# A change to a kernel

A Trainium2 kernel in Tile for eight cores. Each change is traced through the code before it is run; then its result is given, and at the end why.

## The inputs

From the reference program:

~~~python
kernel_name = 'mk_seq_postln_d1_jaxref_r8_ee2948'
_drawn_inputs = setup_float32
def setup_float32(seed: int=0):
    np.random.seed(seed)
    _w = jnp.asarray
    def _L0_attn_setup():
        import jax, jax.numpy as jnp
        import numpy as np
        D_MODEL = 128
        N_HEADS = 16
        SEQ_LEN = 256
        BATCH = 4
        D_HEAD = D_MODEL // N_HEADS
        key = jax.random.key(0)
        ks = jax.random.split(key, 5)
        s = 1.0 / np.sqrt(D_MODEL)
        x = jax.random.normal(ks[0], (BATCH, SEQ_LEN, D_MODEL), dtype=jnp.float32)
        W_qkv = jax.random.uniform(ks[1], (3 * D_MODEL, D_MODEL), jnp.float32, -s, s)
        b_qkv = jax.random.uniform(ks[2], (3 * D_MODEL,), jnp.float32, -s, s)
        W_o = jax.random.uniform(ks[3], (D_MODEL, D_MODEL), jnp.float32, -s, s)
        b_o = jax.random.uniform(ks[4], (D_MODEL,), jnp.float32, -s, s)
        return {'x': x, 'W_qkv': W_qkv, 'b_qkv': b_qkv, 'W_o': W_o, 'b_o': b_o}
    _L0_attn_in = _L0_attn_setup()
    def _L0_ffn_setup():
        import jax, jax.numpy as jnp
        import numpy as np
        B, T, D = (2, 256, 128)
        DCD = 512
        RET = 128
        NEXP = 512
        NKEYS = 64
        H = 4
        KPH = 8
        key = jax.random.key(0)
        ks = jax.random.split(key, 10)
        s = lambda k, shape, scale: jax.random.normal(k, shape, jnp.float32) * scale
        return {'hidden_states': jax.random.normal(ks[0], (B, T, D), jnp.float32), 'Wg': s(ks[1], (D, DCD), 0.02), 'bg': jnp.zeros((DCD,), jnp.float32), 'Wu': s(ks[2], (D, DCD), 0.02), 'bu': jnp.zeros((DCD,), jnp.float32), 'Wd': s(ks[3], (DCD, D), 0.02), 'bd': jnp.zeros((D,), jnp.float32), 'Wq': s(ks[4], (D, RET * H), 0.02), 'keys': s(ks[5], (H, NKEYS, 2, RET // 2), 0.02), 'down_embed': s(ks[6], (NEXP, D), 0.02), 'up_embed': s(ks[7], (NEXP, D), 0.02)}
    _L0_ffn_in = _L0_ffn_setup()
    _d = {'L0_attn_x': _L0_attn_in['x'], 'L0_attn_W_qkv': _L0_attn_in['W_qkv'], 'L0_attn_b_qkv': _L0_attn_in['b_qkv'], 'L0_attn_W_o': _L0_attn_in['W_o'], 'L0_attn_b_o': _L0_attn_in['b_o'], 'L0_ffn_Wg': _L0_ffn_in['Wg'], 'L0_ffn_bg': _L0_ffn_in['bg'], 'L0_ffn_Wu': _L0_ffn_in['Wu'], 'L0_ffn_bu': _L0_ffn_in['bu'], 'L0_ffn_Wd': _L0_ffn_in['Wd'], 'L0_ffn_bd': _L0_ffn_in['bd'], 'L0_ffn_Wq': _L0_ffn_in['Wq'], 'L0_ffn_keys': _L0_ffn_in['keys'], 'L0_ffn_down_embed': _L0_ffn_in['down_embed'], 'L0_ffn_up_embed': _L0_ffn_in['up_embed']}
    _x0 = _d['L0_attn_x']
    _d['L0_attn_x'] = jax.random.normal(jax.random.fold_in(jax.random.key(0), 1), (4, 1024, 128), dtype=_x0.dtype)
    del _x0
    return _d
def setup_float32(seed=0):
    import zlib
    import numpy as np
    out = dict(_drawn_inputs(seed))
    spreads = {'L0_ffn_bg': (0.0, 0.8), 'L0_ffn_bu': (0.0, 0.8), 'L0_ffn_bd': (0.0, 0.1)}
    factors = {'L0_ffn_Wg': 4.416,
     'L0_ffn_Wu': 4.35,
     'L0_ffn_Wd': 3.949,
     'L0_ffn_Wq': 8.0,
     'L0_ffn_keys': 8.0,
     'L0_ffn_down_embed': 7.049,
     'L0_ffn_up_embed': 7.42}
    for name, (base, spread) in spreads.items():
        noise = np.random.default_rng([zlib.crc32(name.encode()), seed]).standard_normal(out[name].shape)
        drawn = base * np.exp(spread * noise) if base else spread * noise
        out[name] = jnp.asarray(drawn.astype(out[name].dtype))
    for name, factor in factors.items():
        out[name] = (out[name] * factor).astype(out[name].dtype)
    return out
def setup_inputs():
    return {k: jnp.asarray(v).astype(jnp.bfloat16) for k, v in setup_float32(0).items()}
~~~

## The kernel

This version passes the check below.

~~~python
import ml_dtypes
import numpy as np
from concourse import bass, mybir
from concourse.replica_groups import get_cc_xor_peer_info
ACT = mybir.ActivationFunctionType
ALU = mybir.AluOpType
AX = mybir.AxisListType
ENG = mybir.EngineType
BF = mybir.dt.bfloat16
F32 = mybir.dt.float32
I32 = mybir.dt.int32
NEG = -1.0e30
EPS = 1e-5
SAFE = 50.0
RT8 = float(1.0 / np.sqrt(8.0))
def input_shard_spec():
    return {"L0_attn_x": (("core_a", "core_b"), None, None)}
def kernel(tc, ins, outs):
    nc = tc.nc
    x = ins["L0_attn_x"]
    out = outs[0]
    bf = ml_dtypes.bfloat16
    k_ = np.arange(128)[:, None]
    i_ = np.arange(64)[None, :]
    q_ = np.arange(128)[:, None]
    c_ = np.arange(256)[None, :]
    eye_d = nc.inline_tensor(np.eye(128, dtype=bf), name="eye_c")
    cmask = np.stack(
        [
            np.concatenate([np.where(k_ <= 2 * i_ + hf, 0.0, NEG), np.where(c_ <= 2 * q_ + hf, 0.0, NEG)], axis=1)
            for hf in (0, 1)
        ]
    ).astype(bf)
    cmask_d = nc.inline_tensor(cmask, name="cmask_c")
    p_ = np.arange(128)[:, None]
    fc = np.concatenate(
        [
            ((p_ % 32) // 8 == np.arange(4)[None, :]),
            (p_ // 8 == np.arange(16)[None, :]),
            (p_ == np.arange(16)[None, :]),
        ],
        axis=1,
    ).astype(np.float32)
    fc_d = nc.inline_tensor(fc, name="fc_c")
    with (
        tc.sbuf_pool(name="const", bufs=1) as cp,
        tc.sbuf_pool(name="work", bufs=2) as wp,
        tc.sbuf_pool(name="pp", bufs=4) as pp,
        tc.sbuf_pool(name="psl", bufs=2) as psl,
        tc.psum_pool(name="ps_s", bufs=2) as ps_s,
        tc.psum_pool(name="ps_o", bufs=1) as ps_o,
        tc.psum_pool(name="ps_m", bufs=3) as ps_m,
    ):
        half_sp = nc.sync.partition_id() & 1
        half_pe = nc.tensor.partition_id() & 1
        half_pool = nc.gpsimd.partition_id() & 1
        def mm(shape, dt=F32):
            t = ps_m.tile([128, 512], F32, name="mm", tag="mm")
            v = t[:] if dt == F32 else t[:].bitcast(dt)
            return v[: shape[0], : shape[1]]
        ident = cp.tile([128, 128], BF, name="ident")
        wqkv = cp.tile([128, 3, 128], BF, name="wqkv")
        xn = cp.tile([128, 4, 2, 128], BF, name="xn")
        cm = cp.tile([128, 320], BF, name="cm")
        fct = cp.tile([128, 36], F32, name="fct")
        bqkv = cp.tile([128, 3], BF, name="bqkv")
        rows = cp.tile([128, 1280], BF, name="rows")
        va = cp.tile([128, 8, 16, 9], BF, name="va")
        pz = [cp.tile([128, 16, 128], BF, name=f"pz{t}") for t in range(2)]
        ones = cp.tile([128, 128], BF, name="ones")
        mhalf = cp.tile([128, 1], F32, name="mhalf")
        warm = cp.tile([128, 1], F32, name="warm")
        xr = x[0].rearrange("(c p two) d -> p c two d", two=2, p=128)
        nc.sync.dma_start(out=xn[:, 0:1], in_=xr[:, 0:1])
        nc.scalar.dma_start(out=ident[:], in_=eye_d[:, :])
        nc.scalar.dma_start(out=wqkv[:], in_=ins["L0_attn_W_qkv"][:, :].rearrange("(a p) d -> p a d", p=128))
        with nc.allow_non_contiguous_dma(reason="bias columns"):
            nc.sync.dma_start(out=bqkv[:], in_=ins["L0_attn_b_qkv"][:].rearrange("(a p) -> p a", p=128))
        nc.sync.dma_start(out=fct[:], in_=fc_d[:, :])
        nc.sync.dma_start(out=cm[:, 0:64], in_=cmask_d[bass.ds(half_sp, 1), :, 0:64].rearrange("o p d -> (o p) d"))
        nc.sync.dma_start(out=xn[:, 1:4], in_=xr[:, 1:4])
        jm = fct[:, 0:4]
        hm = fct[:, 4:20]
        r16 = fct[:, 20:36]
        wqm = cp.tile([128, 576], BF, name="wqm")
        nc.vector.memset(wqm[:].bitcast(F32), 0.0)
        nc.vector.memset(mhalf[:], -0.5)
        nc.scalar.activation(warm[:], mhalf[:], ACT.Exp)
        nc.gpsimd.memset(va[:, :, :, 8], 1.0)
        nc.gpsimd.memset(pz[0][:, :, 0:64], 0.0)
        nc.gpsimd.memset(rows[:].bitcast(F32), 0.0)
        nc.gpsimd.memset(ones[:], 1.0)
        nc.gpsimd.memset(pz[1][:, :, 0:64], 0.0)
        wo = cp.tile([128, 128], BF, name="wo")
        nc.sync.dma_start(out=wo[:], in_=ins["L0_attn_W_o"][:, :])
        wq = cp.tile([128, 4, 2, 64], BF, name="wq")
        for p in range(2):
            nc.sync.dma_start(
                out=wq[:, :, p, :], in_=ins["L0_ffn_Wq"][:, p * 256 : (p + 1) * 256].rearrange("d (h n) -> d h n", h=4)
            )
        keys = cp.tile([128, 2, 128], BF, name="keys")
        nc.sync.dma_start(
            out=keys[:],
            in_=ins["L0_ffn_keys"][:, :, :, :].rearrange("h k p n -> (h k) (p n)").rearrange("(a q) n -> q a n", q=128),
        )
        de = cp.tile([128, 4, 128], BF, name="de")
        nc.sync.dma_start(out=de[:], in_=ins["L0_ffn_down_embed"][:, :].rearrange("(c p) d -> p c d", p=128))
        nc.sync.dma_start(out=rows[0:1, 1152:1280], in_=ins["L0_attn_b_o"][None, :])
        wg = cp.tile([128, 512], BF, name="wg")
        nc.sync.dma_start(out=wg[:], in_=ins["L0_ffn_Wg"][:, :])
        nc.sync.dma_start(out=rows[0:1, 0:512], in_=ins["L0_ffn_bg"][None, :])
        wu = cp.tile([128, 512], BF, name="wu")
        nc.sync.dma_start(out=wu[:], in_=ins["L0_ffn_Wu"][:, :])
        nc.sync.dma_start(out=rows[0:1, 512:1024], in_=ins["L0_ffn_bu"][None, :])
        wd = cp.tile([128, 4, 128], BF, name="wd")
        nc.sync.dma_start(out=wd[:], in_=ins["L0_ffn_Wd"][:, :].rearrange("(c p) d -> p c d", p=128))
        ue = cp.tile([128, 4, 128], BF, name="ue")
        nc.sync.dma_start(out=ue[:], in_=ins["L0_ffn_up_embed"][:, :].rearrange("(c p) d -> p c d", p=128))
        nc.sync.dma_start(out=rows[0:1, 1024:1152], in_=ins["L0_ffn_bd"][None, :])
        nc.sync.dma_start(out=cm[:, 64:320], in_=cmask_d[bass.ds(half_sp, 1), :, 64:320].rearrange("o p d -> (o p) d"))
        wT = cp.tile([128, 256], BF, name="wT")
        wqT1 = cp.tile([128, 128], BF, name="wqT1")
        bqf = cp.tile([128, 3], F32, name="bqf")
        bqm = cp.tile([128, 4], F32, name="bqm")
        xT = cp.tile([128, 1024], BF, name="xT")
        qT = cp.tile([128, 512], BF, name="qT")
        kT = cp.tile([128, 1024], BF, name="kT")
        qm = cp.tile([128, 4, 512], BF, name="qm")
        xq = cp.tile([128, 4, 128], BF, name="xq")
        def transpose_x(c):
            px = mm([128, 256], BF)
            for e in range(2):
                nc.tensor.transpose(px[:, e * 128 : (e + 1) * 128], xn[:, c, e, :], ident[:])
            nc.scalar.copy(
                xT[:, c * 256 : (c + 1) * 256].rearrange("d (p e) -> d p e", e=2),
                px.rearrange("d (e p) -> d p e", e=2),
            )
        def my_tokens(c, n):
            v = xT[:, c * 256 : (c + n) * 256].rearrange("d (i two) -> d i two", two=2)
            return v[:, :, bass.ds(half_pe, 1)].rearrange("d i o -> d (i o)")
        def project_k(c):
            cs = slice(c * 256, (c + 1) * 256)
            pk = mm([128, 256])
            nc.tensor.matmul(pk, lhsT=wT[:, 0:128], rhs=xT[:, cs], start=True, stop=True)
            nc.scalar.activation(kT[:, cs], pk, ACT.Identity, bias=bqf[:, 1:2])
        def project_q(c):
            pq = mm([128, 512])
            for j in range(4):
                nc.tensor.matmul(
                    pq[:, j * 128 : (j + 1) * 128],
                    lhsT=wqm[:, j * 136 : j * 136 + 128],
                    rhs=my_tokens(c, 1),
                    start=True,
                    stop=True,
                )
            nc.vector.tensor_tensor(
                qm[:, :, c * 128 : (c + 1) * 128],
                pq.rearrange("p (j q) -> p j q", j=4),
                bqm[:, :, None].to_broadcast([128, 4, 128]),
                op=ALU.add,
            )
        def project_v(c):
            pv = mm([128, 256])
            for a in range(2):
                cs = slice(c * 256 + a * 128, c * 256 + (a + 1) * 128)
                nc.tensor.matmul(
                    pv[:, a * 128 : (a + 1) * 128], lhsT=xT[:, cs], rhs=wT[:, 128:256], start=True, stop=True
                )
            nc.vector.tensor_copy(
                va[:, 2 * c : 2 * (c + 1), :, 0:8], pv.rearrange("p (a h d) -> p a h d", h=16, d=8)
            )
        def first_block():
            transpose_x(0)
            pw = mm([128, 384], BF)
            for a in range(3):
                nc.tensor.transpose(pw[:, a * 128 : (a + 1) * 128], wqkv[:, a, :], ident[:])
            nc.vector.tensor_copy(
                wqm[:].rearrange("x (j r) -> x j r", r=144)[:, :, 0:128].rearrange("x j (g k) -> x j g k", k=32)[:, :, :, 0:8],
                pw[:, 0:128].rearrange("x (g j k) -> x j g k", j=4, k=8),
            )
            nc.vector.tensor_copy(wT[:], pw[:, 128:384])
            nc.vector.tensor_copy(wqT1[:], pw[:, 0:128])
            nc.vector.tensor_copy(bqf[:], bqkv[:])
            nc.vector.tensor_tensor(bqm[:], jm, bqf[:, 0:1].to_broadcast([128, 4]), op=ALU.mult)
            project_q(0)
            project_k(0)
        def more_blocks():
            project_v(0)
            yield
            for c in range(1, 4):
                transpose_x(c)
                yield
                project_k(c)
                yield
                project_q(c)
                yield
                project_v(c)
                yield
        nc.gpsimd.tensor_copy(xq[:], xn[:, :, bass.ds(half_pool, 1), :].rearrange("p c o d -> p (c o) d"))
        onslow = cp.tile([128, 4, 128], BF, name="onslow")
        restm = cp.tile([128, 128], BF, name="restm")
        o_tiles = {}
        def scores(t, kt, hh, negm=None):
            s = ps_s.tile([128, 2, 512], F32, name="s", tag="s")
            diag, diag2 = kt == 2 * t, kt == 2 * t + 1
            more = negm is not None
            for b in range(2):
                g = 2 * hh + b
                lo = t * 128 + (64 if diag2 else 0)
                w = 64 if diag2 else 128
                nc.tensor.matmul(
                    s[:, b, 0 : 4 * w].rearrange("p (j q) -> p j q", j=4),
                    lhsT=kT[32 * g : 32 * g + 32, kt * 128 : (kt + 1) * 128],
                    rhs=qm[32 * g : 32 * g + 32, :, lo : lo + w],
                    start=True,
                    stop=not (diag or diag2 or more),
                    skip_group_check=True,
                )
            for b in range(2):
                g = 2 * hh + b
                w = 64 if diag2 else 128
                sv = s[:, b, 0 : 4 * w].rearrange("p (j q) -> p j q", j=4)
                if more:
                    nc.tensor.matmul(
                        sv,
                        lhsT=ones[:],
                        rhs=negm[:, 4 * g : 4 * g + 4, 128 - w : 128],
                        start=False,
                        stop=not (diag or diag2),
                        skip_group_check=True,
                    )
                if diag or diag2:
                    nc.tensor.matmul(
                        sv[:, :, 0:64],
                        lhsT=ident[:],
                        rhs=cm[:, None, 0:64].to_broadcast([128, 4, 64]),
                        start=False,
                        stop=True,
                        skip_group_check=True,
                    )
            if diag2:
                p = pz[t % 2][:, 8 * hh : 8 * hh + 8, :]
                nc.scalar.activation(
                    p[:, :, 64:128].rearrange("p (b j) q -> p b j q", b=2),
                    s[:, :, 0:256].rearrange("p b (j q) -> p b j q", j=4),
                    ACT.Exp,
                    scale=RT8,
                )
            else:
                pt_ = (psl if more else pp).tile([128, 8, 128], BF, name="p", tag="p")
                p = pt_[:]
                nc.scalar.activation(p.rearrange("p h q -> p (h q)"), s[:].rearrange("p b q -> p (b q)"), ACT.Exp, scale=RT8)
            return p
        def values(t, kt, hh, p):
            if kt == 0 and hh == 0:
                o_tiles[t] = ps_o.tile([128, 16, 9], F32, name="o_ps")
            o_ps = o_tiles[t]
            for h in range(8):
                nc.tensor.matmul(
                    o_ps[:, hh * 8 + h, :],
                    lhsT=p[:, h, :],
                    rhs=va[:, kt, hh * 8 + h, :],
                    start=kt == 0 and hh == 0 and h == 0,
                    stop=kt == 2 * t + 1 and hh == 1 and h == 7,
                    skip_group_check=True,
                )
        def normalise(t, on):
            o_ps = o_tiles[t]
            rec = wp.tile([128, 16], F32, name="rec")
            nc.vector.reciprocal(rec[:], o_ps[:, :, 8])
            nc.vector.tensor_tensor(
                on.rearrange("p (h d) -> p h d", h=16),
                o_ps[:, :, 0:8],
                rec[:, :, None].to_broadcast([128, 16, 8]),
                op=ALU.mult,
            )
        sqq = cp.tile([128, 12, 128], BF, name="sqq")
        hmb = cp.tile([128, 16], BF, name="hmb")
        nq = cp.tile([128, 2, 16], BF, name="nq")
        n2 = cp.tile([16, 2], F32, name="n2")
        n3 = cp.tile([16, 1], F32, name="n3")
        good = cp.tile([128, 1], BF, name="good")
        bad = cp.tile([128, 1], I32, name="bad")
        def bound():
            pq = mm([128, 512])
            nc.tensor.matmul(pq, lhsT=wqT1[:], rhs=my_tokens(0, 4), start=True, stop=True)
            nc.vector.tensor_scalar(qT[:], pq, bqf[:, 0:1], None, op0=ALU.add)
            nc.gpsimd.tensor_tensor(sqq[:, 0:4].rearrange("p a b -> p (a b)"), qT[:], qT[:], op=ALU.mult)
            nc.gpsimd.tensor_tensor(sqq[:, 4:12].rearrange("p a b -> p (a b)"), kT[:], kT[:], op=ALU.mult)
            yield
            yield
            yield
            yield
            pn2 = mm([128, 192])
            for a in range(12):
                nc.tensor.matmul(pn2[:, a * 16 : (a + 1) * 16], lhsT=sqq[:, a, :], rhs=hmb[:], start=True, stop=True)
            nc.vector.tensor_reduce(
                nq[:, 0], pn2[:, 0:64].rearrange("p (a h) -> p h a", h=16), axis=AX.X, op=ALU.max
            )
            nc.vector.tensor_reduce(
                nq[:, 1], pn2[:, 64:192].rearrange("p (a h) -> p h a", h=16), axis=AX.X, op=ALU.max
            )
            yield
            pn3 = mm([16, 256], BF)
            for a in range(2):
                nc.tensor.transpose(pn3[:, a * 128 : (a + 1) * 128], nq[:, a], ident[:])
            nc.vector.tensor_reduce(n2[:], pn3.rearrange("p (a t) -> p a t", a=2), axis=AX.X, op=ALU.max)
            nc.vector.tensor_tensor(n3[:], n2[:, 0:1], n2[:, 1:2], op=ALU.mult)
            nc.vector.tensor_scalar(good[0:16], n3[:], 8.0 * SAFE * SAFE, None, op0=ALU.is_le)
            yield
            pgd = mm([128, 1])
            nc.tensor.matmul(pgd, lhsT=ones[:], rhs=good[:], start=True, stop=True)
            nc.vector.tensor_scalar(bad[:], pgd, 15.5, None, op0=ALU.is_lt)
            yield
        def slow_attention():
            for t in range(4):
                nk = 256 * (t + 1)
                m2 = wp.tile([128, 2, 16], F32, name="m2")
                for h in range(16):
                    g, j = h // 4, h % 4
                    for c in range(0, nk, 512):
                        n = min(512, nk - c)
                        s = ps_s.tile([128, 2, 512], F32, name="s", tag="s")
                        last = c + n == nk
                        nc.tensor.matmul(
                            s[:, 0, 0:n],
                            lhsT=qm[32 * g : 32 * g + 32, j, t * 128 : (t + 1) * 128],
                            rhs=kT[32 * g : 32 * g + 32, c : c + n],
                            start=True,
                            stop=not last,
                            skip_group_check=True,
                        )
                        if last:
                            nc.tensor.matmul(
                                s[:, 0, n - 256 : n],
                                lhsT=ident[:],
                                rhs=cm[:, 64:320],
                                start=False,
                                stop=True,
                                skip_group_check=True,
                            )
                        nc.vector.tensor_reduce(m2[:, c // 512, h : h + 1], s[:, 0, 0:n], axis=AX.X, op=ALU.max)
                nm = wp.tile([128, 16], BF, name="nm")
                if nk > 512:
                    nc.vector.tensor_tensor(m2[:, 0, :], m2[:, 0, :], m2[:, 1, :], op=ALU.max)
                nc.vector.tensor_scalar(nm[:], m2[:, 0, :], -1.0, None, op0=ALU.mult)
                pn = mm([16, 128], BF)
                nc.tensor.transpose(pn, nm[:], ident[:])
                negm = wp.tile([128, 16, 128], BF, name="negm")
                nc.vector.memset(negm[:].rearrange("p a b -> p (a b)").bitcast(F32), 0.0)
                for h in range(16):
                    nc.vector.tensor_scalar(negm[0:16, h, :], pn, r16[0:16, h : h + 1], None, op0=ALU.mult)
                for kt in range(2 * t + 2):
                    for hh in range(2):
                        values(t, kt, hh, scores(t, kt, hh, negm))
                normalise(t, onslow[:, t, :])
        woT = cp.tile([128, 128], BF, name="woT")
        wqT = cp.tile([128, 4, 128], BF, name="wqT")
        kbd = cp.tile([128, 4, 2, 64], BF, name="kbd")
        wsim = cp.tile([128, 4, 2, 64], BF, name="wsim")
        deT = cp.tile([128, 512], BF, name="deT")
        wdh = cp.tile([128, 4, 128], BF, name="wdh")
        ueh = cp.tile([128, 4, 128], BF, name="ueh")
        every = cp.tile([128, 4, 8, 128], BF, name="every")
        def weights():
            p1 = mm([128, 128], BF)
            nc.tensor.transpose(p1, wo[:], ident[:])
            nc.vector.tensor_copy(woT[:], p1)
            yield
            pb = mm([1, 128])
            nc.tensor.matmul(pb, lhsT=bqkv[:, 2:3], rhs=woT[:], start=True, stop=True)
            nc.vector.tensor_tensor(rows[0:1, 1152:1280], pb, rows[0:1, 1152:1280], op=ALU.add)
            yield
            p1 = mm([128, 512], BF)
            for h in range(4):
                nc.tensor.transpose(
                    p1[:, h * 128 : (h + 1) * 128], wq[:, h].rearrange("d p n -> d (p n)"), ident[:]
                )
            nc.vector.tensor_copy(wqT[:], p1.rearrange("p (a b) -> p a b", a=4))
            yield
            p1 = mm([128, 256], BF)
            for a in range(2):
                nc.tensor.transpose(p1[:, a * 128 : (a + 1) * 128], keys[:, a, :], ident[:])
            for p in range(2):
                nc.vector.tensor_copy(
                    kbd[64 * p : 64 * p + 64, :, p, :],
                    p1[64 * p : 64 * p + 64, :].rearrange("n (h k) -> n h k", h=4),
                )
            yield
            p1 = mm([128, 512])
            for h in range(4):
                nc.tensor.matmul(
                    p1[:, h * 128 : (h + 1) * 128],
                    lhsT=wqT[:, h, :],
                    rhs=kbd[:, h, :, :].rearrange("n p k -> n (p k)"),
                    start=True,
                    stop=True,
                )
            nc.vector.tensor_copy(wsim[:].rearrange("p a b c -> p (a b c)"), p1)
            yield
            p1 = mm([128, 512], BF)
            for c in range(4):
                nc.tensor.transpose(p1[:, c * 128 : (c + 1) * 128], de[:, c, :], ident[:])
            nc.vector.tensor_copy(deT[:], p1)
            yield
        def ln_stats(r):
            st = wp.tile([128, 6], F32, name="st")
            nc.vector.bn_stats(st[:], r)
            mv = wp.tile([128, 2], F32, name="mv")
            nc.vector.bn_aggr(mv[:], st[:])
            ve = wp.tile([128, 1], F32, name="ve")
            nc.vector.tensor_scalar(ve[:], mv[:, 1:2], EPS, None, op0=ALU.add)
            rs = wp.tile([128, 1], F32, name="rs")
            nc.gpsimd.tensor_tensor(rs[:], ve[:], mhalf[:], op=ALU.pow)
            return mv, rs
        def ln_apply(r, o, mv, rs):
            nc.vector.tensor_scalar(o, r, mv[:, 0:1], rs[:], op0=ALU.subtract, op1=ALU.mult)
        def ffn(t, on):
            tail = t == 3
            nc.vector.copy_predicated(on, bad[:].to_broadcast([128, 128]), onslow[:, t, :])
            p1 = mm([128, 128], BF)
            nc.tensor.transpose(p1, on, ident[:])
            oT = wp.tile([128, 128], BF, name="oT")
            nc.vector.tensor_copy(oT[:], p1)
            yield
            p2 = mm([128, 128])
            nc.tensor.matmul(p2, lhsT=ones[:], rhs=rows[:, 1152:1280], start=True, stop=False)
            nc.tensor.matmul(p2, lhsT=ident[:], rhs=xq[:, t, :], start=False, stop=False)
            nc.tensor.matmul(p2, lhsT=oT[:], rhs=woT[:], start=False, stop=True)
            mv, rs = ln_stats(p2)
            yield
            hb = wp.tile([128, 128], BF, name="hb")
            ln_apply(p2, hb[:], mv, rs)
            yield
            p1 = mm([128, 128], BF)
            nc.tensor.transpose(p1, hb[:], ident[:])
            hT = wp.tile([128, 128], BF, name="hT")
            nc.vector.tensor_copy(hT[:], p1)
            yield
            p1 = mm([128, 512])
            nc.tensor.matmul(p1, lhsT=hT[:], rhs=wsim[:].rearrange("p a b c -> p (a b c)"), start=True, stop=True)
            sim = wp.tile([128, 4, 2, 64], F32, name="sim")
            nc.scalar.copy(sim[:].rearrange("p a b c -> p (a b c)"), p1)
            mx = wp.tile([128, 4, 2, 8], F32, name="mx")
            for h in range(4):
                for p in range(2):
                    nc.vector.max(mx[:, h, p, :], sim[:, h, p, :])
            z = wp.tile([128, 4, 88], F32, name="z")
            e = wp.tile([128, 4, 88], F32, name="e")
            nc.gpsimd.tensor_tensor(
                z[:, :, 24:88], sim[:, :, 1, :], mx[:, :, 1, 0:1].to_broadcast([128, 4, 64]), op=ALU.subtract
            )
            nc.gpsimd.tensor_tensor(
                z[:, :, 0:8], sim[:, :, 0, 0:8], mx[:, :, 0, 0:1].to_broadcast([128, 4, 8]), op=ALU.subtract
            )
            nc.vector.tensor_tensor(
                z[:, :, 8:24].rearrange("p h (a k) -> p h a k", a=2),
                mx[:],
                mx[:, :, :, 0:1].to_broadcast([128, 4, 2, 8]),
                op=ALU.subtract,
            )
            if not tail:
                yield
            pg = mm([128, 512])
            for c in range(4):
                cs = slice(c * 128, (c + 1) * 128)
                nc.tensor.matmul(pg[:, cs], lhsT=rows[:, cs], rhs=ones[:], start=True, stop=False)
                nc.tensor.matmul(pg[:, cs], lhsT=wg[:, cs], rhs=hT[:], start=False, stop=True)
            tg = wp.tile([128, 512], BF, name="tg")
            nc.scalar.activation(tg[:], pg, ACT.Tanh, scale=0.5)
            ag = wp.tile([128, 512], BF, name="ag")
            nc.vector.scalar_tensor_tensor(ag[:], in0=tg[:], scalar=1.0, in1=pg, op0=ALU.add, op1=ALU.mult)
            if not tail:
                yield
            nc.scalar.activation(e[:], z[:], ACT.Exp)
            pr = wp.tile([128, 4, 8, 8], F32, name="pr")
            nc.vector.tensor_tensor(
                pr[:],
                e[:, :, 8:16, None].to_broadcast([128, 4, 8, 8]),
                e[:, :, None, 16:24].to_broadcast([128, 4, 8, 8]),
                op=ALU.mult,
            )
            top = wp.tile([128, 4, 8], F32, name="top")
            for h in range(4):
                nc.vector.max(top[:, h, :], pr[:, h, :, :])
            ee = wp.tile([128, 4, 8, 64], F32, name="ee")
            for h in range(3 if tail else 4):
                nc.gpsimd.tensor_tensor(
                    ee[:, h],
                    e[:, h, 0:8, None].to_broadcast([128, 8, 64]),
                    e[:, h, None, 24:88].to_broadcast([128, 8, 64]),
                    op=ALU.mult,
                )
            if tail:
                for i in range(8):
                    nc.scalar.activation(ee[:, 3, i, :], e[:, 3, 24:88], ACT.Copy, scale=e[:, 3, i : i + 1])
            zs = wp.tile([128, 4], F32, name="zs")
            nc.vector.tensor_reduce(zs[:], top[:], axis=AX.X, op=ALU.add)
            rz = wp.tile([128, 4], F32, name="rz")
            nc.vector.reciprocal(rz[:], zs[:])
            if not tail:
                yield
            pu = mm([128, 512])
            for c in range(4):
                cs = slice(c * 128, (c + 1) * 128)
                nc.tensor.matmul(
                    pu[:, cs], lhsT=rows[:, 512 + c * 128 : 512 + (c + 1) * 128], rhs=ones[:], start=True, stop=False
                )
                nc.tensor.matmul(pu[:, cs], lhsT=wu[:, cs], rhs=hT[:], start=False, stop=True)
            au = wp.tile([128, 512], BF, name="au")
            nc.vector.tensor_tensor(au[:], ag[:], pu, op=ALU.mult)
            if not tail:
                yield
            pe = mm([128, 512])
            for c in range(4):
                cs = slice(c * 128, (c + 1) * 128)
                nc.tensor.matmul(pe[:, cs], lhsT=deT[:, cs], rhs=hT[:], start=True, stop=True)
            te = wp.tile([128, 512], BF, name="te")
            nc.scalar.activation(te[:], pe, ACT.Tanh, scale=0.5)
            ph = wp.tile([128, 4, 512], BF, name="ph")
            sp = wp.tile([128, 4], F32, name="sp")
            def select(h):
                eh = ee[:, h].rearrange("p i j -> p (i j)")
                nc.vector.scalar_tensor_tensor(
                    ph[:, h, :],
                    in0=eh,
                    scalar=top[:, h, 7:8],
                    in1=eh,
                    op0=ALU.is_ge,
                    op1=ALU.mult,
                    accum_out=sp[:, h : h + 1],
                )
            if tail:
                select(0)
                select(1)
            ae = wp.tile([128, 512], BF, name="ae")
            nc.vector.scalar_tensor_tensor(ae[:], in0=te[:], scalar=1.0, in1=pe, op0=ALU.add, op1=ALU.mult)
            if not tail:
                yield
            dg = wp.tile([128, 4, 128], BF, name="dg")
            for h in range(4):
                if tail:
                    nc.scalar.activation(dg[:, h, :], ident[:], ACT.Copy, scale=rz[:, h : h + 1])
                else:
                    nc.vector.tensor_scalar(dg[:, h, :], ident[:], rz[:, h : h + 1], None, op0=ALU.mult)
            if not tail:
                yield
                select(0)
                select(1)
                yield
            select(2)
            select(3)
            st = wp.tile([128, 1], F32, name="st1")
            nc.vector.tensor_tensor(sp[:], sp[:], rz[:], op=ALU.mult)
            nc.vector.tensor_reduce(st[:], sp[:], axis=AX.X, op=ALU.add)
            nc.vector.tensor_scalar(restm[:, 127:128], st[:], -1.0, 4.0, op0=ALU.mult, op1=ALU.add)
            if not tail:
                yield
            pt = mm([128, 512])
            for c in range(4):
                cs = slice(c * 128, (c + 1) * 128)
                for h in range(4):
                    nc.tensor.matmul(
                        pt[:, cs],
                        lhsT=ph[:, h, cs],
                        rhs=dg[:, h, :],
                        start=h == 0,
                        stop=h == 3 and c < 3,
                    )
                if c == 3:
                    nc.tensor.matmul(pt[:, cs], lhsT=restm[:], rhs=ident[:], start=False, stop=True)
            ce = wp.tile([128, 512], BF, name="ce")
            nc.vector.tensor_tensor(ce[:], ae[:], pt, op=ALU.mult)
            if not tail:
                yield
            py = mm([128, 128])
            nc.tensor.matmul(py, lhsT=ones[:], rhs=rows[:, 1024:1152], start=True, stop=False)
            nc.tensor.matmul(py, lhsT=ident[:], rhs=hb[:], start=False, stop=False)
            for c in range(4):
                nc.tensor.matmul(py, lhsT=au[:, c * 128 : (c + 1) * 128], rhs=wdh[:, c, :], start=False, stop=False)
            for c in range(4):
                nc.tensor.matmul(py, lhsT=ce[:, c * 128 : (c + 1) * 128], rhs=ueh[:, c, :], start=False, stop=c == 3)
            mv, rs = ln_stats(py)
            yield
            ln_apply(py, every[:, t, 0, :], mv, rs)
            yield
        def send(t, cc):
            sem = cc.sems[t]
            if t == 0:
                cc.wait_entry_barrier(synchronizes=[every[:, :, 1:8, :]])
            for arm in tc.SwitchCoreId([ENG.Pool], n=128):
                r = arm.logical % 8
                if r == 0:
                    cc.wait_inc(sem, 80, acquire=[every[:, t, 1:8, :]])
                else:
                    peer = get_cc_xor_peer_info(arm.logical, r)
                    cc.remote_dma(
                        every[:, t, r, :],
                        every[:, t, 0, :],
                        remote_sem=sem,
                        pid=peer.peer_pid,
                        routing_id=peer.peer_routing_id,
                        dma_engine_mask=peer.peer_dma_mask,
                    )
            ov = out[:, t * 256 : (t + 1) * 256, :].rearrange("b (p two) d -> p b (two d)", two=2)
            nc.sync.dma_start(out=ov, in_=every[:, t].rearrange("p (b two) d -> p b (two d)", two=2))
        def background():
            yield from more_blocks()
            yield from bound()
            yield from weights()
        with tc.manual_schedule(engines={ENG.PE, ENG.Activation, ENG.DVE}):
            first_block()
            nc.vector.memset(good[:], 0.0)
            nc.gpsimd.tensor_copy(hmb[:], hm)
            nc.gpsimd.memset(kbd[:].rearrange("p a b c -> p (a b c)").bitcast(F32), 0.0)
            nc.gpsimd.memset(onslow[:].rearrange("p a b -> p (a b)").bitcast(F32), 0.0)
            nc.gpsimd.memset(restm[:].bitcast(F32), 0.0)
            nc.gpsimd.tensor_scalar(wdh[:], wd[:], 0.5, 0.0, op0=ALU.mult, op1=ALU.add)
            nc.gpsimd.tensor_scalar(ueh[:], ue[:], 0.5, 0.0, op0=ALU.mult, op1=ALU.add)
            nc.gpsimd.memset(every[:].rearrange("p a b c -> p (a b c)").bitcast(F32), 0.0)
            with tc.collective(replica_groups=[list(range(8))], shared_outs=[every[:]], sems=4) as cc:
                gens = [background()]
                units = [(t, kt, hh) for t in range(4) for kt in range(2 * t + 2) for hh in range(2)]
                pend = []
                ons = {}
                def work(t):
                    yield from ffn(t, ons[t][:])
                    send(t, cc)
                    yield
                def advance():
                    while gens:
                        try:
                            next(gens[0])
                            return
                        except StopIteration:
                            gens.pop(0)
                def flush():
                    u, p = pend.pop(0)
                    values(*u, p)
                    t, kt, hh = u
                    if kt == 2 * t + 1 and hh == 1:
                        on = wp.tile([128, 128], BF, name="on", bufs=3)
                        normalise(t, on[:])
                        ons[t] = on
                        if t == 1:
                            while gens:
                                advance()
                            flag = nc.values_load(
                                bad[0:1, 0:1], engines=(ENG.PE, ENG.Activation, ENG.DVE), min_val=0, max_val=1
                            )
                            with tc.If(flag > 0):
                                slow_attention()
                            gens.append(work(0))
                        if t >= 1:
                            gens.append(work(t))
                for u in units:
                    pend.append((u, scores(*u)))
                    advance()
                    if len(pend) > 2:
                        flush()
                    advance()
                while pend:
                    flush()
                while gens:
                    advance()
~~~

## The check

Each version is built for the chip and then run in the instruction-level simulator with its race detector on. The run must end, and the outputs must be finite and agree with the reference within bounds. A version can fail by a data race, a semaphore race, a deadlock, NaN or inf, wrong values, a read of memory that it has not written, or a refusal by the build. The simulator fills memory that was never written with NaN and refuses most reads of bytes that still belong to an earlier tile. Tile gives a tile its slot at its first write; tiles of one tag take their slots in the order in which the code first writes them, while other ready work may be reordered; a deadlock over slots is found when the kernel is built.

## Change 1, to the kernel above

~~~diff
--- before.py
+++ after.py
@@ -185,8 +185,6 @@
             project_q(0)
             project_k(0)
         def more_blocks():
-            project_v(0)
-            yield
             for c in range(1, 4):
                 transpose_x(c)
                 yield
@@ -415,9 +413,10 @@
             return mv, rs
         def ln_apply(r, o, mv, rs):
             nc.vector.tensor_scalar(o, r, mv[:, 0:1], rs[:], op0=ALU.subtract, op1=ALU.mult)
-        def ffn(t, on):
+        def ffn(t, on, guard):
             tail = t == 3
-            nc.vector.copy_predicated(on, bad[:].to_broadcast([128, 128]), onslow[:, t, :])
+            if guard:
+                nc.vector.copy_predicated(on, bad[:].to_broadcast([128, 128]), onslow[:, t, :])
             p1 = mm([128, 128], BF)
             nc.tensor.transpose(p1, on, ident[:])
             oT = wp.tile([128, 128], BF, name="oT")
@@ -542,7 +541,7 @@
                 if tail:
                     nc.scalar.activation(dg[:, h, :], ident[:], ACT.Copy, scale=rz[:, h : h + 1])
                 else:
-                    nc.vector.tensor_scalar(dg[:, h, :], ident[:], rz[:, h : h + 1], None, op0=ALU.mult)
+                    nc.gpsimd.tensor_scalar(dg[:, h, :], ident[:], rz[:, h : h + 1], 0.0, op0=ALU.mult, op1=ALU.add)
             if not tail:
                 yield
                 select(0)
@@ -604,62 +603,61 @@
                     )
             ov = out[:, t * 256 : (t + 1) * 256, :].rearrange("b (p two) d -> p b (two d)", two=2)
             nc.sync.dma_start(out=ov, in_=every[:, t].rearrange("p (b two) d -> p b (two d)", two=2))
-        def background():
-            yield from more_blocks()
-            yield from bound()
-            yield from weights()
-        with tc.manual_schedule(engines={ENG.PE, ENG.Activation, ENG.DVE}):
-            first_block()
-            nc.vector.memset(good[:], 0.0)
-            nc.gpsimd.tensor_copy(hmb[:], hm)
-            nc.gpsimd.memset(kbd[:].rearrange("p a b c -> p (a b c)").bitcast(F32), 0.0)
-            nc.gpsimd.memset(onslow[:].rearrange("p a b -> p (a b)").bitcast(F32), 0.0)
-            nc.gpsimd.memset(restm[:].bitcast(F32), 0.0)
-            nc.gpsimd.tensor_scalar(wdh[:], wd[:], 0.5, 0.0, op0=ALU.mult, op1=ALU.add)
-            nc.gpsimd.tensor_scalar(ueh[:], ue[:], 0.5, 0.0, op0=ALU.mult, op1=ALU.add)
-            nc.gpsimd.memset(every[:].rearrange("p a b c -> p (a b c)").bitcast(F32), 0.0)
-            with tc.collective(replica_groups=[list(range(8))], shared_outs=[every[:]], sems=4) as cc:
-                gens = [background()]
-                units = [(t, kt, hh) for t in range(4) for kt in range(2 * t + 2) for hh in range(2)]
-                pend = []
-                ons = {}
-                def work(t):
-                    yield from ffn(t, ons[t][:])
+        def run(gen):
+            for _ in gen:
+                pass
+        first_block()
+        nc.vector.memset(good[:], 0.0)
+        nc.gpsimd.tensor_copy(hmb[:], hm)
+        nc.gpsimd.memset(kbd[:].rearrange("p a b c -> p (a b c)").bitcast(F32), 0.0)
+        nc.gpsimd.memset(onslow[:].rearrange("p a b -> p (a b)").bitcast(F32), 0.0)
+        nc.gpsimd.memset(restm[:].bitcast(F32), 0.0)
+        nc.gpsimd.tensor_scalar(wdh[:], wd[:], 0.5, 0.0, op0=ALU.mult, op1=ALU.add)
+        nc.gpsimd.tensor_scalar(ueh[:], ue[:], 0.5, 0.0, op0=ALU.mult, op1=ALU.add)
+        nc.gpsimd.memset(every[:].rearrange("p a b c -> p (a b c)").bitcast(F32), 0.0)
+        with tc.collective(replica_groups=[list(range(8))], shared_outs=[every[:]], sems=4) as cc:
+            units = [(t, kt, hh) for t in range(4) for kt in range(2 * t + 2) for hh in range(2)]
+            pend = []
+            def finish_tile(t):
+                on = wp.tile([128, 128], BF, name="on")
+                normalise(t, on[:])
+                if t < 2:
+                    run(ffn(t, on[:], False))
+                    return
+                if t == 2:
+                    flag = nc.values_load(
+                        bad[0:1, 0:1],
+                        engines=(ENG.PE, ENG.Activation, ENG.DVE, ENG.Pool),
+                        min_val=0,
+                        max_val=1,
+                    )
+                    with tc.If(flag > 0):
+                        slow_attention()
+                        for i in range(2):
+                            run(ffn(i, onslow[:, i, :], False))
+                run(ffn(t, on[:], True))
+                if t == 2:
+                    for i in range(3):
+                        send(i, cc)
+                else:
                     send(t, cc)
-                    yield
-                def advance():
-                    while gens:
-                        try:
-                            next(gens[0])
-                            return
-                        except StopIteration:
-                            gens.pop(0)
-                def flush():
-                    u, p = pend.pop(0)
-                    values(*u, p)
-                    t, kt, hh = u
-                    if kt == 2 * t + 1 and hh == 1:
-                        on = wp.tile([128, 128], BF, name="on", bufs=3)
-                        normalise(t, on[:])
-                        ons[t] = on
-                        if t == 1:
-                            while gens:
-                                advance()
-                            flag = nc.values_load(
-                                bad[0:1, 0:1], engines=(ENG.PE, ENG.Activation, ENG.DVE), min_val=0, max_val=1
-                            )
-                            with tc.If(flag > 0):
-                                slow_attention()
-                            gens.append(work(0))
-                        if t >= 1:
-                            gens.append(work(t))
-                for u in units:
-                    pend.append((u, scores(*u)))
-                    advance()
-                    if len(pend) > 2:
-                        flush()
-                    advance()
-                while pend:
+            def flush():
+                u, p = pend.pop(0)
+                values(*u, p)
+                t, kt, hh = u
+                if kt == 2 * t + 1 and hh == 1:
+                    finish_tile(t)
+            for n, u in enumerate(units):
+                if n == 4:
+                    run(more_blocks())
+                if n == 5:
+                    run(weights())
+                if n == 24:
+                    run(bound())
+                pend.append((u, scores(*u)))
+                if n == 0:
+                    project_v(0)
+                if len(pend) > 2:
                     flush()
-                while gens:
-                    advance()
+            while pend:
+                flush()
~~~

### Trace

1. The hunks in order.
 - `more_blocks` loses `project_v(0)`, which writes `va[:, 0:2]`.
 - `ffn` gains `guard` around `copy_predicated`, which touches `on`, `bad`, `onslow`.
 - For t<3, `dg` moves from DVE to `nc.gpsimd.tensor_scalar` with scalars `rz` and 0.0.
 - `manual_schedule`, `background`, `work`, `advance` go. `run`, `finish_tile` and fixed points n==0, 4, 5, 24 come in.
 - `on` drops from `bufs=3` to the pool's 2.
 - The branch moves to t==2, gains `ENG.Pool`, and now holds two `ffn` calls.
 - Sends 0, 1, 2 happen together after `ffn(2)`; send 3 happens after `ffn(3)`.

2. Unit numbering: t=0 is n 0..3, t=1 is 4..11, t=2 is 12..23, t=3 is 24..39. `flush` runs once `len(pend) > 2`, so step n flushes unit n-2. Tile 0 (unit 3) finishes at n=5, tile 1 (unit 11) at n=13, tile 2 (unit 23) at n=25, tile 3 (unit 39) in the final `while pend`.

3. Is `va` written before `values` reads it? `project_v(0)` runs at n=0 and writes `va[:, 0:2]`. The first `values` is at n=2 with kt=0, and t=0 needs only kt 0 and 1. At n=4 `more_blocks` fills c=1..3 (kT, qm, va) before `scores(1,0,0)`. Units 2 and 3 flush after that with c=0 data. The column of ones comes from `memset(va[:, :, :, 8], 1.0)`. Every read has its writer.

4. Are the `ffn` weights ready at tile 0? `weights()` runs at n=5 before the scores and flush of that step, so `woT`, `wsim`, `deT` and `rows[0:1, 1152:1280]` are written before `ffn(0)`. `wdh`, `ueh`, `restm` and the zeroed `kbd` come from the GpSimd lines before the collective. All are traced earlier in code, so dependencies follow.

5. Is `bad` written before its readers? `bound()` runs at n=24; it needs qT from `my_tokens(0, 4)`, all of kT, `hmb`, and `good` zeroed with rows 0:16 set. `values_load` reads it at n=25. `ffn(0)` and `ffn(1)` ran with guard False and do not read it. Inside the branch the slow results for tiles 0 and 1 go through `ffn(i, onslow[:, i, :], False)`, rewriting `every[:, i, 0, :]` before any send. Tiles 2 and 3 take the guarded copy, and `onslow` was memset first. Both outcomes of the flag therefore give sound data.

6. Does the branch use an engine without the flag? `slow_attention` uses PE, ACT and DVE. `ffn` adds GpSimd (`rs`, `z`, `ee`, now `dg`). The load lists PE, Activation, DVE and Pool. No DMA and no send lies inside it. Covered.

7. Tiles alive across the branch: `on(2)` and the probabilities of units 24 and 25, which are kt=0 and sit in `pp` (4 slots). Slow scores use `psl`, or `pz` for diag2, and neither pending unit is in `pz`. `o_ps` of tile 2 has been read by `normalise`; `o_tiles[3]` made in the branch is replaced at `values(3,0,0)`. The single `ps_o` slot is free both times. No slot cycle appears.

8. Slots elsewhere: `on` with 2 slots has one tile in use at a time, since each `finish_tile` runs its `ffn` to the end. In `ffn`, `p2` is last read by `ln_apply` before the next `mm`; `pg`, `pu`, `pe`, `pt`, `py` each have their reader before two more are claimed, against 3 slots. For `pp`, at most three pending tiles exist against 4. PSUM stays 4 + 1 + 3 = 8 banks. SBUF only shrinks.

9. With `manual_schedule` gone, can PE work reorder and break `has_written`? In `pt`, c=0,h=1 waits on `select(1)`, while c=1,h=0 with start=True is ready earlier. The PSUM page of the Trainium skill says a start clears the whole bank's bits on the written quadrants, so letting c=1,h=0 overtake would lose c=0's sum. The same shape is in `pg` (the bias matmul with `rows` is ready before hT) and in `o_ps`, where only h=0 of kt=0 starts. Tile's tracker works per bank within a tensor and gives two TensorE instructions on one bank their queue order, so such matmuls stay in traced order. The exception for different row tiles needs checking: `scores` uses lhsT at partitions 32g.

10. In `scores`, b=0 and b=1 write different banks of `s`, with g=2hh and 2hh+1. The only mix inside a bank is the K=32 matmul followed by the K=128 mask matmul onto the same bytes. It is the same dependent pair in both versions, writing overlapping addresses in order. Scheduler freedom does not alter that pair.

11. Is the new GpSimd operand legal? `dg` (bf16), `ident` (bf16) and `rz[:, h : h + 1]` (fp32 [128,1]) are all in SBUF, so PSUM is not touched. Mult then add 0.0 gives the same diagonal. The immediate is fp32 beside an fp32 pointer. The op pair matches the `wdh` line, which uses two immediates; the pointer form is what differs, and the Trainium skill does not say that GpSimd refuses it. The writes feed PE in `pt`, with `rz` from DVE, both tracked edges between engines.

12. Sends: `send(0)` holds the entry barrier and is still the first send. Peers write only slots 1:8, and local `ln_apply` writes slot 0 for tiles 0 to 2 before the barrier, touching no remote target. `cc.sems[t]` has one semaphore per t, used once, with target 80 unchanged. Core 0 waits on sem 0, 1, 2 in the order its peers send; the peers wait on nothing from core 0 except the barrier. After a send, `every[:, t, 0, :]` is never rewritten. No cycle and no shared count.

13. `pz[0]` serves t=0 and t=2, and `pz[1]` serves t=1 and t=3. Columns 0:64 stay zero from the memsets, also after slow writes to 64:128. The t=2 diag2 exp comes long after the t=0 values in traced order, and overlap edges hold it.

14. Weighing: no certain fault was found. The riskiest change is free scheduling of the multi-group banks `pt`, `pg` and `o_ps`; same-bank queue order for TensorE closes it. Next is the GpSimd `tensor_scalar` with a pointer scalar, whose operands are all SBUF. The forecast is a pass, with some doubt left for the builder.

Verdict before the run: it passes the check (chance of passing: 80 in 100).

### Result

The version passed the check.

## Why change 1 passed

A near version read memory that it had not written, or went out of bounds:

~~~text
concourse.bass_interp.WorkerFailure: Worker process crashed during simulation: 1 (exit code 1), 2 (exit code 1), 3 (exit code 1), 4 (exit code 1), 5 (exit code 1), 6 (exit code 1), 7 (exit code 1), 8 (exit code 1)
Worker 1 raised RuntimeError: Attempt to read data for sbuf tensor woT_191 (id: 46) accessed memory that's uninitialized
(The other workers' errors are in this exception's `raised`, and on stderr.)
~~~

From that version to this one:

~~~diff
--- before.py
+++ after.py
@@ -651,5 +651,5 @@
                 if n == 4:
                     run(more_blocks())
-                if n == 8:
+                if n == 5:
                     run(weights())
                 if n == 24:
~~~

The order is fixed by trace order, which comes from the code: a read is tied only to writes traced before it. `flush` starts when `len(pend) > 2`, so step n flushes unit n-2. Tile 0's last unit is 3, flushed at n = 5, and `finish_tile(0)` then runs `ffn(0)`, whose matmul reads `rhs=woT[:]`. `woT` is written only by `nc.vector.tensor_copy(woT[:], p1)` in `weights()`. In this version `if n == 5: run(weights())` stands before `scores` and `flush` in the same trip, so that write is traced first.

The near version has `if n == 8:`. There `ffn(0)` was traced at n = 5, three trips before any write of `woT`. The message names exactly that tensor, `woT_191`, as uninitialized; the differing line is the only one. `wsim` and `deT` have the same writer, but no run shows their reads failing.

Other inputs also come in time. `project_v(0)` runs at n = 0, before the first `values` at n = 2. `more_blocks()` runs at n = 4, before the scores of t = 1. `bound()` runs at n = 24, before `values_load` at n = 25, and the first guarded `ffn` follows that load. The branch reruns `ffn` for tiles 0 and 1 before `send(0)`, and the load lists `ENG.Pool`.

On a chip. No chip run of this version is shown, and a pass in the simulator leaves that open.

The trace in hindsight. Step 4 decided it, on the counts of step 2: weights at n = 5 precede the flush of unit 3, and the near run confirms the hazard. Step 10 is false in "The only mix inside a bank is the K=32 matmul followed by the K=128 mask matmul": with `negm`, a K=128 `ones[:]` matmul comes between them. Step 12 is loose in "Core 0 waits on sem 0, 1, 2 in the order its peers send": `cc.wait_inc` itself holds no engine here; later accesses to `every[:, t, 1:8, :]`, here the output DMA, wait. Neither changes the result. The pass settles that the build accepts the GpSimd `tensor_scalar` with pointer `rz`, and that leaving `manual_schedule` gave no fault in this simulation.

To carry over. When generator-driven interleaving is replaced by fixed trip numbers, count the trip at which the delayed flush first reaches each consumer and check that every producer's call is traced before it, in that trip or an earlier one.
